# A change to a kernel

A Trainium2 kernel in raw Bass. Each change is traced through the code before it is run; then its result is given, and at the end why.

## The inputs

From the reference program:

~~~python
kernel_name = 'mk_seq_postln_d1_jaxref_r4_f0de2a'
~~~

The reference program's inputs, by name, type and shape:

~~~text
L0_attn_x: float32 [4, 1024, 256]
L0_attn_time_decay: float32 [256]
L0_attn_time_mix_k: float32 [256]
L0_attn_time_mix_v: float32 [256]
L0_attn_time_mix_r: float32 [256]
L0_attn_time_mix_g: float32 [256]
L0_attn_W_r: float32 [256, 256]
L0_attn_W_k: float32 [256, 256]
L0_attn_W_v: float32 [256, 256]
L0_attn_W_g: float32 [256, 256]
L0_attn_W_o: float32 [256, 256]
L0_attn_ln_gamma: float32 [256]
L0_attn_ln_beta: float32 [256]
L0_ffn_w_gate: float32 [704, 256]
L0_ffn_w_up: float32 [704, 256]
L0_ffn_w_down: float32 [256, 704]
~~~

## The kernel

This version passes the check below. Parts that the changes do not touch are left out, as marked.

~~~python
from contextlib import ExitStack
import concourse.bass as bass
from concourse import mybir
F32 = mybir.dt.float32
F32R = mybir.dt.float32r
I32 = mybir.dt.int32
ALU = mybir.AluOpType
ACT = mybir.ActivationFunctionType
AX = mybir.AxisListType
P = 128
B, T, C = 4, 1024, 256
HEADS, D = 16, 16
HID = 704
BLK = 16
KC = C // P
TPB = T // P
MID = P // 2 - 1
NH = (HID + P - 1) // P
HPAD = NH * P
HH = HID // 2
QUADS = HEADS // 4
EPS = 1e-5
TWO_UP = 0x40800000
ROUND_UP = 0x0B400000
ROUND = 1.5 * 2.0 ** 22
BELOW = 1.0 - 2.0 ** -23
R, V, G, K = range(4)
XR = 8
SAFE_DECAY = 1.0
SCAN = 6
LAG_MAX = 7
# ... lines 32 to 38 stand in the diff
        self.b, self.c, self.back = b, c, back
    def count(self, per_tile, more):
        value = self.affine(per_tile * TPB, per_tile * self.c + more)
        return min(value, per_tile * B * TPB) if isinstance(value, int) else value
    def first(self):
        return isinstance(self.b, int) and self.b == 0 and self.c == 0
    def affine(self, per_batch, more):
        return self.b * per_batch + (more + per_batch * self.back)
def wait(eng, sem, value):
    if isinstance(value, int) and value <= 0:
        return
    eng.wait_ge(sem, value)
def tile_at(b, c):
    def tile(lag):
        if isinstance(b, int):
            g = b * TPB + c - lag
            return Tile(g // TPB, g % TPB) if 0 <= g < B * TPB else None
        return Tile(b, (c - lag) % TPB, (c - lag) // TPB)
    return tile
def run_tiles(eng, step, early=None):
    for c in range(TPB):
# ... lines 60 to 62 left out
    with eng.Fori(1, B) as b:
        for c in range(TPB):
# ... lines 65 to 67 left out
def live(n):
    return 0 <= n < NT
def need(eng, sem, tiles, per=1, more=0):
    wait(eng, sem, per * min(tiles, NT) + (more if tiles < NT else 0))
# ... lines 72 to 77 left out
def build(nc, x, time_decay, mix_k, mix_v, mix_r, mix_g, w_r, w_k, w_v, w_g, w_o, gamma, beta,
          w_gate, w_up, w_down, out):
    with ExitStack() as ctx:
        def sb(name, shape, dt=F32):
            return ctx.enter_context(nc.sbuf_tensor(name, shape, dt))[:]
        def sem(name):
            return ctx.enter_context(nc.semaphore(name))
        psum = ctx.enter_context(nc.psum_tensor("psum", [P, 8 * 512], F32))[:]
        B_T, B_O, B_PA, B_PB, B_S0, B_S1, B_GATE, B_UP = (
# ... lines 87 to 90 left out
        turn_bank = (B_UP, B_S1, B_S0, B_GATE)
        down_bank = (B_S0, B_UP, B_S1)
        s_bank = (B_PA, B_PB, B_S0, B_S1)
# ... lines 94 to 106 left out
        tab_decay = sb("tab_decay", [P, KC])
        exceeds = sb("exceeds", [P, KC])
        flag = sb("flag", [P, 1], I32)
        pow_up = sb("pow_up", [P, KC, P // 2])
        inv_up = sb("inv_up", [P, KC])
        pow_t = sb("pow_t", [P, KC, P])
        half_pow = sb("half_pow", [P, KC, P])
        ipow_t = sb("ipow_t", [P, KC, P])
        ipow = sb("ipow", [P, C])
        diag = sb("diag", [P, KC, P])
        half_decay = sb("half_decay", [P, KC, 2 * D])
        gamma_b = sb("gamma_b", [P, C])
        beta_b = sb("beta_b", [P, C])
        proj_t = sb("proj_t", [P, 5, KC, C])
        late = sb("late", [P, 4 * HID + HH])
        gu_in = late[:, 0:2 * NH * C].rearrange("p (i j c) -> p i j c", i=2, j=NH)
        hid, h_grid, h_mag = (late[:, i * HID:(i + 1) * HID] for i in range(3))
        sig_all = late[:, 3 * HID:4 * HID]
        sig_h = sig_all.rearrange("p (a n) -> p a n", a=2)
        late_down = sb("late_down", [P, KC * HID])
# ... lines 127 to 132 stand in the diff
        q_inv = sb("q_inv", [P, 4, HPAD // BLK])
        q_scale = sb("q_scale", [P, 4, HPAD // BLK])
        x_tok = sb("x_tok", [P, XR, C])
        xb = sb("xb", [P, 2, C])
        x_t = sb("x_t", [P, 2, KC, P + 1])
        shift = sb("shift", [P, 2, KC, P])
        mix = sb("mix", [P, 2, 4, KC, P])
        rv = sb("rv", [P, 4, 2, KC, P])
        r_par = sb("r_par", [P, 2, KC, 2, P])
        v_tok = sb("v_tok", [P, 4, C])
        sig_g = sb("sig_g", [P, 2, KC, P])
        gate_pow = sb("gate_pow", [P, 4, KC, P])
        kd = sb("kd", [P, 4, HEADS * 2 * D])
        scores = sb("scores", [P, 2, HEADS, P])
        w_in = scores.rearrange("p a h n -> p (a h n)")[:, 0:5 * KC * C].rearrange(
            "p (i k c) -> p i k c", i=5, k=KC)
        zeros = sb("zeros", [P, P])
        s_half = sb("s_half", [P, KC, 2 * D])
        state = sb("state", [P, 2, KC, 2 * D])
        attn = sb("attn", [P, 2, KC, P])
        u1 = sb("u1", [P, C])
        u = sb("u", [P, C])
        x1 = sb("x1", [P, TPB, C])
# ... lines 156 to 161 left out
        mv = sb("mv", [P, 3, 2])
        veps = sb("veps", [P, 3])
        rstd = sb("rstd", [P, 3])
        nmr = sb("nmr", [P, 3])
# ... lines 166 to 171 left out
        xq = sb("xq", [P, TPB, C])
# ... lines 173 to 178 left out
        td_in, mu_in, ln_in, w_loaded = sem("td_in"), sem("mu_in"), sem("ln_in"), sem("w_loaded")
# ... lines 180 to 198 left out
        h_tr, down_done = sem("h_tr"), sem("down_done")
        x_moved, x_t_ready, rv_ready, v_tok_ready = (
            sem("x_moved"), sem("x_t_ready"), sem("rv_ready"), sem("v_tok_ready"))
        r_par_ready = sem("r_par_ready")
        tanh_ready, x1_ready, x_norm_ready = sem("tanh_ready"), sem("x1_ready"), sem("x_norm_ready")
        x_rstd, y_rstd = sem("x_rstd"), sem("y_rstd")
        x_mean, y_mean = sem("x_mean"), sem("y_mean")
        s_moved, sig_ready, xq_t_ready, h_t_ready = (sem("s_moved"), sem("sig_ready"),
                                                    sem("xq_t_ready"), sem("h_t_ready"))
        s_masked, gate_pow_ready, rstd_ready, rstd2_ready = (
            sem("s_masked"), sem("gate_pow_ready"), sem("rstd_ready"), sem("rstd2_ready"))
        xb_ready, state_ready, xq_ready, hq_ready = (sem("xb_ready"), sem("state_ready"),
                                                    sem("xq_ready"), sem("hq_ready"))
        shifted, mixed, kd_ready, attn_ready, s_half_ready = (
            sem("shifted"), sem("mixed"), sem("kd_ready"), sem("attn_ready"), sem("s_half_ready"))
        ln_step, xquant_step, hid_step, hquant_step, ln2_step = (
            sem("ln_step"), sem("xquant_step"), sem("hid_step"), sem("hquant_step"), sem("ln2_step"))
        y_ready, xq_copied = sem("y_ready"), sem("xq_copied")
        gu_hi_ready, gu_lo_ready, down_moved = (sem("gu_hi_ready"), sem("gu_lo_ready"),
                                               sem("down_moved"))
# ... lines 219 to 224 stand in the diff
        out_rows = out.rearrange("b (c p) f -> (b c) p f", p=P)
        def heads(ap):
            return bass.AP(tensor=ap.tensor, offset=ap.offset,
                           ap=[list(ap.ap[0]), [4 * D, HEADS // 2], [3 * D, 2], [1, D]])
        def kd_pair(slot, pair):
            a = kd[:, slot, 64 * pair:64 * pair + 64]
            return bass.AP(tensor=a.tensor, offset=a.offset,
                           ap=[list(a.ap[0]), [3 * D, 2], [1, D]])
        def blocks(ap, n):
            return ap.rearrange("p (a k) -> p a k", a=n)
        def per_block(ap, n):
            return ap[:, 0:n].unsqueeze(2).broadcast_to([ap.shape[0], n, BLK])
        pieces = [gu_in[:, 0, 0:3].rearrange("p j c -> p (j c)"), gu_in[:, 0, NH - 1],
                  gu_in[:, 0, 3:NH - 1].rearrange("p j c -> p (j c)"),
                  gu_in[:, 1, 0:3].rearrange("p j c -> p (j c)"),
                  gu_in[:, 1, 3:NH - 1].rearrange("p j c -> p (j c)"),
                  down_in[:, 0], down_in[:, 1]]
        blk = ctx.enter_context(nc.Block())
        @blk.sync
        def _(sp):
# ... lines 245 to 256 left out
            for i, m in enumerate(vec):
                sp.dma_start(mu[:, i, :], m.rearrange("(k p) -> p k", p=P),
                             allow_slow_non_contiguous=True).then_inc(mu_in, 16)
# ... lines 260 to 264 left out
            for n in range(-2, NT + DEEP + 1):
                t = n + 2
                if 2 <= t < NT:
                    wait(sp, xb_ready, t + 1 - XR)
                    sp.dma_start(x_tok[:, t % TPB, :], x_rows[t]).then_inc(x_in[t % TPB], 16)
                m = n - DEEP - 1
                if live(m):
                    sp.wait_ge(y_ready, m + 1)
                    sp.dma_start(out_rows[m], y_out[:, m % 2, :]).then_inc(y_stored[m % 2], 16)
            m = NT - 1
            for i in range(2):
                sp.wait_ge(y_stored[i], 16 * B * TPB // 2 + 1)
        @blk.gpsimd
        def _(pool):
# ... lines 279 to 296 left out
            def rstd_of(t, i):
                wait(pool, ln_step if i < 2 else ln2_step, t.count(LN if i < 2 else LN2,
                                                                  (3, 8, 4)[i]))
                if i:
                    wait(pool, x1_ready if i == 1 else y_ready, t.count(1, 0))
                g.tensor_tensor(rstd[:, i:i + 1], veps[:, i:i + 1], neg_half, ALU.pow
                                ).then_inc((rstd_ready, x_rstd, y_rstd)[i], 1)
                if i:
                    ready = x_norm_ready if i == 1 else rstd2_ready
                    wait(pool, (rstd_ready, x_rstd, y_rstd)[i], t.count(1, 1))
                    g.tensor_tensor(nmr[:, i:i + 1], mv[:, i, 0:1], rstd[:, i:i + 1], ALU.mult
                                    ).then_inc((rstd_ready, x_mean, y_mean)[i], 1)
                    wait(pool, (rstd_ready, x_mean, y_mean)[i], t.count(1, 1))
                    g.tensor_tensor(nmr[:, i:i + 1], nmr[:, i:i + 1], minus, ALU.mult
                                    ).then_inc(ready, 1)
            def dequantize(n):
                w = pieces[n]
                rows, cols = w.shape
                a = q_grid[0:rows, n % 2, 0:cols]
                pool.wait_ge(q_step[n % 2], QN * (n // 2 + 1))
                nb = cols // BLK
                g.tensor_tensor(blocks(w, nb), blocks(a, nb),
                                per_block(q_scale[0:rows, n % 4], nb), ALU.mult).then_inc(q_ready, 1)
# ... lines 320 to 323 left out
            def early():
                for n in range(len(pieces)):
                    dequantize(n)
                pad_hidden()
            def step(tile):
                t = tile(0)
                if t is not None:
                    wait(pool, x_t_ready, t.count(1, 1))
                    wait(pool, mixed, t.count(4, -4))
                    g.tensor_tensor(shift[:, t.c % 2], x_t[:, t.c % 2, :, 0:P],
                                    x_t[:, t.c % 2, :, 1:P + 1], ALU.subtract).then_inc(shifted, 1)
                t = tile(4)
                if t is not None:
                    wait(pool, x_in[t.c], t.affine(16, 16))
                    wait(pool, ln_step, t.count(LN, 5 - 2 * LN))
                    g.tensor_tensor(xb[:, t.c % 2], x_tok[:, t.c], beta_b, ALU.add
# ... lines 340 to 345 left out
                if t is not None:
                    wait(pool, hquant_step, t.count(QN, QN))
                    wait(pool, h_tr, t.count(1, -1))
                    nb = HID // BLK
                    g.tensor_tensor(blocks(hq[:, t.c % 2, 0:HID], nb), blocks(h_grid, nb),
                                    per_block(h_scale, nb), ALU.mult).then_inc(hq_ready, 1)
                t = tile(4)
                if t is not None:
                    rstd_of(t, 1)
                    wait(pool, xquant_step, t.count(QN, QN))
                    wait(pool, xq_tr, t.count(1, -1))
                    nb = C // BLK
                    g.tensor_tensor(blocks(xq[:, t.c], nb), blocks(x_grid, nb),
                                    per_block(x_scale, nb), ALU.mult).then_inc(xq_ready, 1)
            def scale_x(m):
                need(pool, xquant_step, m + 1, QN)
                wait(pool, xq_tr, m - TPB + 1)
                nb = C // BLK
                g.tensor_tensor(blocks(xq[:, m % TPB], nb), blocks(x_grid, nb),
                                per_block(x_scale, nb), ALU.mult).then_inc(xq_ready, 1)
            def scale_hidden(m):
                pool.wait_ge(hquant_step, QN * (m + 1))
                wait(pool, h_tr, m - 1)
                nb = HID // BLK
                g.tensor_tensor(blocks(hq[:, m % 2, 0:HID], nb), blocks(h_grid, nb),
                                per_block(h_scale, nb), ALU.mult).then_inc(hq_ready, 1)
            def difference(n):
                pool.wait_ge(x_t_ready, n + 1)
                wait(pool, mixed, 4 * (n - 1))
                g.tensor_tensor(shift[:, n % 2], x_t[:, n % 2, :, 0:P],
                                x_t[:, n % 2, :, 1:P + 1], ALU.subtract).then_inc(shifted, 1)
            def add_beta(p):
                pool.wait_ge(x_in[p % TPB], 16 * (p // TPB + 1))
                wait(pool, norm1_step, N1 * (p - 1))
                g.tensor_tensor(xb[:, p % 2], x_tok[:, p % TPB], beta_b, ALU.add).then_inc(xb_ready, 1)
            def first_rstd(p):
                pool.wait_ge(norm1_step, N1 * p + 3)
                g.tensor_tensor(rstd[:, 0:1], veps[:, 0:1], neg_half, ALU.pow).then_inc(rstd_ready, 1)
            def second_rstd(p):
                pool.wait_ge(norm2_step, N2 * p + 3)
                g.tensor_tensor(rstd[:, 1:2], veps[:, 1:2], neg_half, ALU.pow).then_inc(x_rstd, 1)
            def third_rstd(m):
                pool.wait_ge(norm3_step, N3 * m + 4)
                g.tensor_tensor(rstd[:, 2:3], veps[:, 2:3], neg_half, ALU.pow).then_inc(y_rstd, 1)
            def mask(n, i):
                pool.wait_ge(s_moved, QUADS * n + i + 1)
                q = COPY_ORDER[i]
                a = scores[:, n % 2, 4 * q:4 * q + 4, :]
                g.affine_select(out=a, in_=a, compare_op=ALU.is_ge, fill=0.0, base=0,
                                pattern=[[0, 4], [1, P]], channel_multiplier=-1
                                ).then_inc(s_masked, 1)
            def tiles():
                difference(0)
# ... lines 399 to 405 stand in the diff
                            pool.wait_ge(ln_in, 16 * 2)
                        add_beta(p)
                        first_rstd(p)
                        second_rstd(p)
                    if n == 1:
                        dequantize(4)
                    if n == 2:
                        dequantize(5)
                        dequantize(6)
# ... lines 415 to 427 stand in the diff
            pool.wait_ge(tab_step, TAB)
            def run(general):
                if general:
                    pool.wait_ge(ln_in, 16 * 2)
                    g.memset(half_pow, 0.5).then_inc(pow_reset, 1)
                    run_tiles(pool, step, early)
                else:
                    tiles()
            pool.wait_ge(flag_ready, 2)
            either_path(pool, flag, run)
        @blk.scalar
        def _(act):
            s = nc.scalar
            for w, i in ((w_r, 0), (w_v, 1), (w_g, 2), (w_k, 3), (w_o, 4)):
                act.dma_start(w_in[:, i], w.rearrange("(m p) c -> p m c", p=P)).then_inc(w_loaded, 16)
            act.wait_ge(td_in, 16)
            s.activation(edecay, td, ACT.Exp).then_inc(edecay_done, 1)
            act.wait_ge(edecay_done, 1)
            s.activation(decay, edecay, ACT.Exp, scale=-1.0).then_inc(decay_done, 1)
            act.wait_ge(exceeds_ready, 2)
            s.activation(tab_decay, edecay_min, ACT.Exp, scale=-1.0).then_inc(decay_done, 1)
# ... lines 449 to 459 left out
            for p in range(4):
                rows = slice(32 * p, 32 * p + 32)
                s.copy(half_decay[rows], B_S0[rows, 0:C].rearrange("p (k n) -> p k n", k=KC)[:, :, rows]
# ... lines 463 to 492 left out
            def normalised(dst, src, i, sem):
                s.activation(dst, src, ACT.Identity, bias=nmr[:, i:i + 1], scale=rstd[:, i:i + 1]
                             ).then_inc(sem, 1)
            def step(tile):
# ... lines 497 to 506 left out
                if t is not None:
# ... lines 508 to 512 left out
                    s.activation(sig_g[:, t.c % 2], B_PB[:, 0:256].rearrange("p (k n) -> p k n", k=KC),
                                 ACT.Tanh, scale=0.5).then_inc(tanh_ready, 1)
                t = tile(7)
                if t is not None:
                    wait(act, rstd2_ready, t.count(1, 1))
                    wait(act, y_stored[t.c % 2], t.affine(16 * TPB // 2, 16 * (t.c // 2) + 1))
                    normalised(y_out[:, t.c % 2], u2, 2, y_ready)
# ... lines 520 to 523 left out
                if t is not None:
                    wait(act, h_tr, t.count(1, 1))
                    wait(act, down_done, t.count(1, -1))
# ... lines 527 to 536 left out
                if t is not None:
# ... lines 538 to 540 left out
                    wait(act, xquant_step, t.count(QN, 4 - 4 * QN))
                    normalised(x1[:, t.c], u, 1, x1_ready)
# ... lines 543 to 545 left out
            def copy_x(n):
# ... lines 547 to 551 left out
                prev = x_t[:, n % 2, :, 2:3] if n % TPB == 0 else x_t[:, (n + 1) % 2, :, P:P + 1]
# ... lines 553 to 562 left out
            def split_r(n):
                wait(act, s_done, QUADS * (n - 1))
                for par in range(2):
                    s.activation(r_par[:, n % 2, :, par], B_PA[:, 0:C].rearrange("p (k n) -> p k n", k=KC),
                                 ACT.Copy, scale=parity[:, par:par + 1]).then_inc(r_par_ready, 1)
            def tanh_g(n):
                act.wait_ge(g_k_done, n + 1)
                wait(act, gate_pow_ready, n - 1)
                s.activation(sig_g[:, n % 2], B_PB[:, 0:C].rearrange("p (k n) -> p k n", k=KC),
                             ACT.Tanh, scale=0.5).then_inc(tanh_ready, 1)
            def copy_v(n):
                act.wait_ge(v_tr, n + 1)
                wait(act, u_done, n - 3)
                s.copy(v_tok[:, n % 4], B_T[:, 0:C]).then_inc(v_tok_ready, 1)
            def copy_scores(n, i):
                q = COPY_ORDER[i]
                act.wait_ge(s_done, QUADS * n + q + 1)
                wait(act, o_done, n - 1)
                s.copy(scores[:, n % 2, 4 * q:4 * q + 4, :], s_bank[q].rearrange("p (h n) -> p h n", h=4)
                       ).then_inc(s_moved, 1)
            def silu(m):
                act.wait_ge(gu_done, m + 1)
                wait(act, hid_step, m)
                s.activation(sig_all, gate_out, ACT.Silu).then_inc(sig_ready, 1)
            def copy_hidden(m):
                act.wait_ge(h_tr, m + 1)
                wait(act, down_done, m - 1)
                s.copy(hq_t[:, m % 2, 0:4], B_PA.rearrange("p (h n) -> p h n", h=4)
                       ).then_inc(h_t_ready, 1)
                s.copy(hq_t[:, m % 2, 4:6], B_PB[:, 0:256].rearrange("p (h n) -> p h n", h=2)
                       ).then_inc(h_t_ready, 1)
            def low_x(m):
                act.wait_ge(xq_less, m + 1)
# ... lines 596 to 611 stand in the diff
                        copy_r_v(n)
                    if live(n - 2):
                        high_x(n - 2)
                    if live(n):
                        split_r(n)
                    if live(n - 2):
# ... lines 618 to 623 stand in the diff
                    if n == 3:
                        for i in range(3):
                            move_down(i)
                    if live(n):
                        copy_v(n)
                    if live(n - 1):
                        normalise_x(n - 1)
                    if live(n):
                        for i in range(QUADS):
                            copy_scores(n, i)
# ... lines 634 to 645 stand in the diff
                else:
                    tiles()
            act.wait_ge(flag_ready, 2)
            either_path(act, flag, run)
        @blk.tensor
        def _(pe):
            t_ = nc.tensor
            def transpose_x(t):
                wait(pe, x_in[t.c], t.affine(16, 16))
                wait(pe, x_moved, t.count(1, 0))
                wait(pe, v_tok_ready, t.count(1, -1))
                wait(pe, xq_t_ready, t.count(1, -5))
                for k in range(KC):
                    mm = t_.transpose(B_T[:, k * P:(k + 1) * P],
                                      x_tok[:, t.c, k * P:(k + 1) * P], ident)
                mm.then_inc(x_tr, 1)
            pe.wait_ge(const_step, 6)
            pe.wait_ge(exceeds_ready, 1)
            t_.matmul(B_PB[0:1, 0:KC], ones[:, 0:1], exceeds, start=True, stop=True
                      ).then_inc(exceeds_sum, 1)
# ... lines 666 to 670 left out
            for k in range(KC):
                mm = t_.matmul(B_S0[:, k * P:(k + 1) * P], block, diag[:, k],
# ... lines 673 to 741 left out
            def project_k(dst, slot):
                for k in range(KC):
                    mm = t_.matmul(dst, mix[:, slot, K, k], proj_t[:, K, k],
# ... lines 745 to 761 left out
            def spread_heads(t):
                for hf in range(KC):
                    with pe.Fori(0, D) as j:
                        wait(pe, rv_ready, t.count(1, 1))
                        pe.wait_ge(scan_step, t.count(SCAN * KC * D, SCAN * D * hf) + SCAN * j + 2)
                        for b, i in ((B_S0, 1), (B_S1, 0)):
                            mm = t_.matmul(b[:, 0:P], select, rv[:, t.c % 4, i, hf], start=True, stop=True)
                        mm.then_inc(spread, 1)
            def step(tile):
# ... lines 771 to 790 left out
                if t is not None:
# ... lines 792 to 797 left out
                    project(B_PA, t.c % 2, R)
                    project(B_PA[:, C:2 * C], t.c % 2, V).then_inc(r_v_done, 1)
                    project(B_PB, t.c % 2, G)
                    project(B_PB[:, C:2 * C], t.c % 2, K).then_inc(g_k_done, 1)
# ... lines 802 to 825 left out
                if t is not None:
# ... lines 827 to 831 left out
                    mm.then_inc(down_done, 1)
            def turn_x(n):
                pe.wait_ge(x_in[n % TPB], 16 * (n // TPB + 1))
                pe.wait_ge(v_tok_ready, n)
                turned(B_T, x_tok[:, n % TPB]).then_inc(x_tr, 1)
            def down(m):
                pe.wait_ge(h_t_ready, 2 * (m + 1))
                need(pe, s_moved, m + DEEP, QUADS)
                wait(pe, norm3_step, N3 * (m - 1) + 1)
                for j in range(NH):
                    mm = t_.matmul(B_S0[:, 0:C], hq_t[:, m % 2, j], down_t[:, j],
                                   start=(j == 0), stop=(j == NH - 1))
                mm.then_inc(down_done, 1)
            def sums(p):
                b, c = p // TPB, p % TPB
# ... lines 847 to 849 left out
                wait(pe, s_half_ready, (TPB - 1) * b + c)
# ... lines 851 to 858 left out
                if c:
                    pe.wait_ge(state_ready, (TPB - 1) * b + c)
# ... lines 861 to 872 left out
            def outs(p):
                pe.wait_ge(s_masked, QUADS * (p + 1))
                for i in range(4):
                    hf, par = i // 2, i % 2
                    for q in range(QUADS):
                        h = 8 * hf + 2 * q + par
                        mm = t_.matmul(B_O[32 * q:32 * q + 32, hf * P:(hf + 1) * P],
                                       kd[:, p % 4, 32 * h:32 * h + 32], scores[:, p % 2, 4 * q + i],
                                       start=(p % TPB == 0 and i == 0), stop=(par == 1),
                                       skip_group_check=True)
                mm.then_inc(o_done, 1)
            def scores_of(n):
# ... lines 885 to 888 left out
                wait(pe, norm3_step, N3 * (n - DEEP) + 1)
# ... lines 890 to 892 left out
                if n < DEEP:
# ... lines 894 to 909 left out
            def turn_quantised(m):
                for k in range(KC):
                    mm = t_.matmul(B_T[:, k * P:(k + 1) * P], xq[:, m % TPB, k * P:(k + 1) * P], ident,
# ... lines 913 to 919 left out
            def tiles():
                for n in range(NT + DEEP):
                    p, m2, m3 = n - 1, n - 2, n - 3
                    if live(n - DEEP):
                        down(n - DEEP)
# ... lines 925 to 927 left out
                    if live(n):
# ... lines 929 to 931 left out
                        project(B_PA, n % 2, R)
                    if live(p):
                        pe.wait_ge(attn_ready, p + 1)
                        wait(pe, hid_step, min(m2, NT))
# ... lines 936 to 938 left out
                    if live(n):
                        project(B_PA[:, C:2 * C], n % 2, V).then_inc(r_v_done, 1)
# ... lines 941 to 946 left out
                    if live(n):
                        pe.wait_ge(mixed, 4 * n + 4)
                        wait(pe, s_moved, QUADS * (n - 1) + 2)
                        project(B_PB, n % 2, G)
# ... lines 951 to 962 left out
                    if live(m2):
                        need(pe, norm1_step, p, N1, 4)
# ... lines 965 to 976 left out
                    if n == 1:
                        for i in range(4, 8):
                            if turn_bank[i % 4] is B_GATE:
                                pe.wait_ge(norm1_step, 4)
# ... lines 981 to 987 left out
                    if live(m3):
                        pe.wait_ge(hq_ready, m3 + 1)
                        need(pe, s_moved, n, QUADS, 2)
                        wait(pe, h_t_ready, 2 * m3)
                        hidden_turned(m3 % 2).then_inc(h_tr, 1)
# ... lines 993 to 1003 left out
        def _(dve):
# ... lines 1005 to 1007 left out
            def chained(ins, sem, value):
                ins.then_inc(sem, 1)
                wait(dve, sem, value)
            def grid(k, src, dst, nb, scale, inv, mag, sem, at):
                rows = src.shape[0]
                s3, d3, m = blocks(src, nb), blocks(dst, nb), mag[0:rows, 0:nb * BLK]
                sc, iv = scale[0:rows, 0:nb], inv[0:rows, 0:nb]
# ... lines 1015 to 1018 left out
                elif k == 1:
                    ins = v.tensor_scalar(sc, sc, 1.0 / 6.0, 1e-12, ALU.mult, ALU.max)
                elif k == 2:
                    ins = v.reciprocal(iv, sc)
                elif k == 3:
                    ins = v.scalar_tensor_tensor(d3, s3, -BELOW, per_block(inv[0:rows], nb),
                                                 ALU.mult, ALU.mult)
# ... lines 1026 to 1028 left out
                elif k == 5:
                    ins = v.scalar_tensor_tensor(dst, m, ROUND, dst, ALU.max, ALU.add)
# ... lines 1031 to 1042 left out
            v.tensor_reduce(parity, first, AX.X, ALU.add).then_inc(tab_step, 1)
# ... lines 1044 to 1047 left out
            for k in range(KC):
                v.tensor_tensor_scan(pow_up[:, k], tab_decay[:, k:k + 1].broadcast_to([P, P // 2]),
                                     zeros[:, 0:P // 2], 1.0, ALU.mult, ALU.add
# ... lines 1051 to 1053 left out
            for k in range(KC):
                v.tensor_tensor_scan(pow_t[:, k], tab_decay[:, k:k + 1].broadcast_to([P, P]),
                                     zeros, inv_up[:, k:k + 1], ALU.mult, ALU.add
# ... lines 1057 to 1059 left out
            v.tensor_scalar(half_pow, pow_t, 0.5, None, ALU.mult).then_inc(tab_step, 1)
            for k in range(KC):
                v.tensor_scalar(diag[:, k], ident, pow_up[:, k, P // 2 - 1:P // 2], None, ALU.mult
                                ).then_inc(tab_step, 1)
            v.tensor_scalar(minus_ident, ident, -1.0, None, ALU.mult).then_inc(tab_step, 1)
            def quantize(n, k):
# ... lines 1066 to 1079 left out
                grid(k, w, q_grid[0:rows, n % 2, 0:cols], cols // BLK, q_scale[:, n % 4],
                     q_inv[:, n % 4], q_mag[:, n % 2], q_step[n % 2], lambda i: QN * (n // 2) + i)
            def weights(*ns):
                for k in range(QN):
# ... lines 1084 to 1099 left out
            def norm(k, src, n, sem, t, first):
# ... lines 1101 to 1104 left out
                elif k == 1:
                    settle_dve(n)
                    v.bn_aggr(mv[:, n], stats[:, n]).then_inc(sem, 1)
                else:
                    v.tensor_scalar(veps[:, n:n + 1], mv[:, n, 1:2], EPS, None, ALU.add
                                    ).then_inc(sem, 1)
            def scan_heads(t):
# ... lines 1112 to 1114 left out
                for hf in range(KC):
# ... lines 1116 to 1118 left out
                    with dve.Fori(0, D) as j:
# ... lines 1120 to 1124 left out
                        v.tensor_scalar(select, block, select_row[:, bass.ds(j, 1)], None, ALU.mult
                                        ).then_inc(scan_step, 1)
                        dve.wait_ge(spread, t.count(KC * D, hf * D) + j + 1)
                        v.tensor_tensor(scan_kv, kd[:, t.c % 4, hf * P:(hf + 1) * P], B_S0[:, 0:P],
                                        ALU.mult).then_inc(scan_step, 1)
                        dve.wait_ge(scan_step, done + SCAN * j + 3)
                        settle_dve(3)
                        v.tensor_tensor_scan(scan_state, decay[:, hf:hf + 1].broadcast_to([P, P]),
                                             scan_kv, carry, ALU.mult, ALU.add
                                             ).then_inc(scan_step, 1)
                        dve.wait_ge(scan_step, done + SCAN * j + 4)
                        v.tensor_tensor(scan_out, scan_state, B_S1[:, 0:P], ALU.mult
# ... lines 1137 to 1139 left out
                        v.tensor_tensor(scan_sum[:, hf], scan_sum[:, hf], scan_out, ALU.add
                                        ).then_inc(scan_step, 1)
            def step(tile):
# ... lines 1143 to 1145 left out
                def mix_of(i):
# ... lines 1147 to 1152 left out
                    for k in range(KC):
                        ins = v.scalar_tensor_tensor(
                            mix[:, t0.c % 2, i, k], shift[:, t0.c % 2, k], mu[:, i, k:k + 1],
                            x_t[:, t0.c % 2, k, 1:P + 1], ALU.mult, ALU.add)
                    ins.then_inc(mixed, 1)
                def xgrid(k):
# ... lines 1159 to 1163 left out
                    grid(k, x1[:, tx.c], x_grid, C // BLK, x_scale, x_inv, x_mag, xquant_step,
                         lambda i: tx.count(QN, i))
                def hgrid(k):
# ... lines 1167 to 1171 left out
                    grid(k, hid, h_grid, HID // BLK, h_scale, h_inv, h_mag, hquant_step,
                         lambda i: t6.count(QN, i))
# ... lines 1174 to 1183 left out
                def norm3(k):
                    if t7 is not None:
                        if k == 0:
                            wait(dve, ln2_step, t7.count(LN2, 1))
                        norm(k, u2, 2, ln2_step, t7, 2)
                def gated(i):
                    if t5 is None:
                        return
                    if i == 0:
                        wait(dve, hquant_step, t5.count(QN, 0))
                    wait(dve, sig_ready, t5.count(2, i + 1))
                    v.tensor_tensor(hid[:, i * HH:(i + 1) * HH], sig_h[:, i], B_UP[:, 0:HH], ALU.mult
                                    ).then_inc(hid_step, 1)
                if t4 is not None:
# ... lines 1198 to 1201 left out
                    v.tensor_tensor(attn[:, t4.c % 2], scan_sum, gate_pow[:, t4.c % 4], ALU.mult
# ... lines 1203 to 1205 left out
                if t7 is not None:
                    wait(dve, down_done, t7.count(1, 1))
                    wait(dve, y_ready, t7.count(1, 0))
                    v.tensor_tensor(u2, B_PA[:, 0:C], x1[:, t7.c], ALU.add).then_inc(ln2_step, 1)
# ... lines 1210 to 1224 left out
                if t4 is not None:
                    v.scalar_tensor_tensor(u1, B_GATE[:, 0:C], mv[:, 0, 0:1], gamma_b,
                                           ALU.subtract, ALU.mult).then_inc(ln_step, 1)
                hgrid(4)
                if t4 is not None:
# ... lines 1230 to 1233 left out
                    v.scalar_tensor_tensor(u, u1, rstd[:, 0:1], xb[:, t4.c % 2], ALU.mult, ALU.add
                                           ).then_inc(ln_step, 1)
                if t1 is not None:
# ... lines 1237 to 1241 left out
                    v.scalar_tensor_tensor(gate_pow[:, t1.c % 4], sig_g[:, t1.c % 2], 1.0, half_pow,
                                           ALU.add, ALU.mult).then_inc(gate_pow_ready, 1)
# ... lines 1244 to 1249 left out
                mix_of(R)
                mix_of(V)
                mix_of(G)
                mix_of(K)
                for k in range(QN):
                    xgrid(k)
                gated(1)
            def mix_in(n, i):
                if i == 0:
                    dve.wait_ge(shifted, n + 1)
                    wait(dve, r_v_done, n - 1)
                    wait(dve, g_k_done, n - 1)
                for k in range(KC):
                    ins = v.scalar_tensor_tensor(
                        mix[:, n % 2, i, k], shift[:, n % 2, k], mu[:, i, k:k + 1],
                        x_t[:, n % 2, k, 1:P + 1], ALU.mult, ALU.add)
                ins.then_inc(mixed, 1)
            def keys(n):
# ... lines 1268 to 1270 left out
                v.tensor_tensor(heads(kd[:, n % 4]),
                                B_PB[:, C:2 * C].rearrange("p (a b i) -> p a b i", b=2, i=D),
                                ipow.rearrange("p (a b i) -> p a b i", b=2, i=D), ALU.mult
                                ).then_inc(kd_ready, 1)
            def gate_power(n):
                dve.wait_ge(tanh_ready, n + 1)
                v.scalar_tensor_tensor(gate_pow[:, n % 4], sig_g[:, n % 2], 1.0, half_pow,
                                       ALU.add, ALU.mult).then_inc(gate_pow_ready, 1)
            def gated_out(p):
                dve.wait_ge(o_done, p + 1)
                dve.wait_ge(gate_pow_ready, p + 1)
                wait(dve, wo_done, p - 1)
                v.tensor_tensor(attn[:, p % 2], B_O[:, 0:256].rearrange("p (k n) -> p k n", k=KC),
                                gate_pow[:, p % 4], ALU.mult).then_inc(attn_ready, 1)
            def state_half(p):
                b, c = p // TPB, p % TPB
                wait(dve, state_ready, (TPB - 1) * b + c)
                part = B_O[:, 256:256 + 4 * D].rearrange("p (k n) -> p k n", k=KC)
                v.tensor_tensor(s_half, part, half_decay, ALU.mult).then_inc(s_half_ready, 1)
            def state_next(p):
                dve.wait_ge(s_half_ready, (TPB - 1) * (p // TPB) + p % TPB + 1)
                v.tensor_tensor(state[:, (p + 1) % 2], s_half, half_decay, ALU.mult
                                ).then_inc(state_ready, 1)
            def statistics(src, i, sem):
                v.bn_stats(stats[:, i], src).then_inc(sem, 1)
            def moments(i, sem, value, alone):
                dve.wait_ge(sem, value)
                if alone:
                    settle_dve(i)
                v.bn_aggr(mv[:, i], stats[:, i]).then_inc(sem, 1)
# ... lines 1301 to 1310 stand in the diff
                if k == 0:
                    dve.wait_ge(hid_step, m + 1)
                    wait(dve, hq_ready, m)
                grid(k, hid, h_grid, HID // BLK, h_scale, h_inv, h_mag, hquant_step,
                     lambda i: QN * m + i)
            def xstep(p, k):
                if not live(p):
                    return
                if k == 0:
                    dve.wait_ge(x1_done, p + 1)
                    wait(dve, xq_ready, p)
                grid(k, x1[:, p % TPB], x_grid, C // BLK, x_scale, x_inv, x_mag, xquant_step,
                     lambda i: QN * p + i)
            def between(n, i):
                if n == 1:
                    quantize(4, i)
                if n == 2:
                    quantize(5, i)
                    quantize(6, i)
            def tiles():
                for n in range(NT + DEEP):
                    p, m3, m4 = n - 1, n - 3, n - DEEP
# ... lines 1333 to 1382 stand in the diff
                        dve.wait_ge(xb_ready, p + 1)
                        wait(dve, x1_done, p)
                        v.scalar_tensor_tensor(u, u1, rstd[:, 0:1], xb[:, p % 2], ALU.mult, ALU.add
                                               ).then_inc(norm1_step, 1)
# ... lines 1387 to 1430 stand in the diff
                    dve.wait_ge(select_step, 1)
                    v.memset(scan_sum, 0.0).then_inc(scan_step, 1)
                    run_tiles(dve, step, early)
                else:
                    tiles()
            dve.wait_ge(flag_ready, 2)
            either_path(dve, flag, run)
_INS = ["L0_attn_x", "L0_attn_time_decay", "L0_attn_time_mix_k", "L0_attn_time_mix_v",
        "L0_attn_time_mix_r", "L0_attn_time_mix_g", "L0_attn_W_r", "L0_attn_W_k", "L0_attn_W_v",
        "L0_attn_W_g", "L0_attn_W_o", "L0_attn_ln_gamma", "L0_attn_ln_beta", "L0_ffn_w_gate",
        "L0_ffn_w_up", "L0_ffn_w_down"]
_OUTS = [((B, T, C), "float32")]
def kernel(**inputs):
    import numpy as _np
    import concourse.bacc as _bacc
    from concourse import mybir as _mybir
    from concourse.bass_utils import run_bass_kernel_spmd as _run
    nc = _bacc.Bacc("TRN2", target_bir_lowering=False, num_devices=1)
    arrays, args = {}, []
    for name in _INS:
# ... lines 1451 to 1460 left out
~~~

## The check

Each version is built for the chip and then run in the instruction-level simulator with its race detector on. The run must end, and the outputs must be finite and agree with the reference within bounds. A version can fail by a data race, a semaphore race, a deadlock, NaN or inf, wrong values, a read of memory that it has not written, or a refusal by the build. The simulator fills memory that was never written with NaN and refuses most reads of bytes that still belong to an earlier tile.

## Change 1, to the kernel above

~~~diff
--- before.py
+++ after.py
@@ -32,7 +32,7 @@
 DEEP = 4
 NT = B * TPB
 TAB, LN, LN2, QN = 12, 8, 4, 7
-N1, N2, N3 = 5, 4, 5
+N1, N2, N3 = 5, 3, 4
 COPY_ORDER = (0, 1, 3, 2)
 class Tile:
     def __init__(self, b, c, back=0):
@@ -127,6 +127,7 @@
         down_in = late_down.rearrange("p (m n) -> p m n", m=KC)
         y_out = late_down[:, 2 * C:4 * C].rearrange("p (a n) -> p a n", a=2)
         u2 = late_down[:, 4 * C:5 * C]
+        y_sum = sb("y_sum", [P, 2, C])
         gu_hi = sb("gu_hi", [P, KC, 2 * HID], F32R)
         gu_lo = sb("gu_lo", [P, KC, 2 * HID], F32R)
         down_t = sb("down_t", [P, NH, C])
@@ -219,6 +220,7 @@
         norm1_step, norm2_step, norm3_step = (
             sem("norm1_step"), sem("norm2_step"), sem("norm3_step"))
         x1_done, xq_less = sem("x1_done"), sem("xq_less")
+        x_shift, y_shift = sem("x_shift"), sem("y_shift")
         x_in = [sem(f"x_in{i}") for i in range(XR)]
         y_stored = [sem(f"y_stored{i}") for i in range(2)]
         x_rows = x.rearrange("b (c p) f -> (b c) p f", p=P)
@@ -399,7 +401,7 @@
                 for n in range(NT + DEEP):
                     p = n - 1
                     if n == 0:
-                        for i in range(4):
+                        for i in range(3):
                             dequantize(i)
                     if live(p):
                         if p == 0:
@@ -415,13 +417,15 @@
                         pad_hidden()
                     if live(n - 3):
                         scale_hidden(n - 3)
+                    if live(n - DEEP):
+                        third_rstd(n - DEEP)
                     if live(n):
                         for i in range(QUADS):
                             mask(n, i)
-                    if live(n - DEEP):
-                        third_rstd(n - DEEP)
                     if live(n + 1):
                         difference(n + 1)
+                    if n == 0:
+                        dequantize(3)
                     if live(p):
                         scale_x(p)
             pool.wait_ge(zeroed, 2)
@@ -596,16 +600,25 @@
                 wait(act, gu_done, m - 1)
                 s.copy(xq_lo[:, m % 2], B_T[:, 0:C].rearrange("p (k n) -> p k n", k=KC)
                        ).then_inc(xq_t_ready, 1)
+            def bias(i, moments, value, rsem, rvalue, shift):
+                act.wait_ge(moments, value)
+                s.activation(nmr[:, i:i + 1], mv[:, i, 0:1], ACT.Copy, scale=-1.0).then_inc(shift, 1)
+                act.wait_ge(rsem, rvalue)
+                act.wait_ge(shift, 2 * rvalue - 1)
+                s.activation(nmr[:, i:i + 1], nmr[:, i:i + 1], ACT.Copy, scale=rstd[:, i:i + 1]
+                             ).then_inc(shift, 1)
             def normalise_x(p):
-                act.wait_ge(norm2_step, N2 * (p + 1))
+                bias(1, norm2_step, N2 * p + 2, x_rstd, p + 1, x_shift)
+                act.wait_ge(x_shift, 2 * (p + 1))
                 wait(act, norm3_step, N3 * (p - TPB) + 1)
                 normalised(x1[:, p % TPB], u, 1, x1_done)
             def normalise_y(m):
-                act.wait_ge(norm3_step, N3 * (m + 1))
+                bias(2, norm3_step, N3 * m + 3, y_rstd, m + 1, y_shift)
+                act.wait_ge(y_shift, 2 * (m + 1))
                 act.wait_ge(y_stored[m % 2], 16 * (m // 2) + 1)
-                normalised(y_out[:, m % 2], u2, 2, y_ready)
+                normalised(y_out[:, m % 2], y_sum[:, m % 2], 2, y_ready)
             def tiles():
-                for n in range(NT + DEEP):
+                for n in range(NT + DEEP + 1):
                     if live(n - 3):
                         silu(n - 3)
                     if live(n):
@@ -618,6 +631,8 @@
                         low_x(n - 2)
                     if live(n):
                         tanh_g(n)
+                    if live(n - DEEP - 1):
+                        normalise_y(n - DEEP - 1)
                     if n == 0:
                         for i in range(4):
                             high_part(i)
@@ -634,12 +649,10 @@
                     if n == 1:
                         for i in range(4, 8):
                             high_part(i)
+                    if live(n - 3):
+                        copy_hidden(n - 3)
                     if live(n + 1):
                         copy_x(n + 1)
-                    if live(n - 3):
-                        copy_hidden(n - 3)
-                    if live(n - DEEP):
-                        normalise_y(n - DEEP)
             def run(general):
                 if general:
                     run_tiles(act, step, early)
@@ -1301,10 +1314,6 @@
             def steady(i, sem, value):
                 dve.wait_ge(sem, value)
                 v.tensor_scalar(veps[:, i:i + 1], mv[:, i, 1:2], EPS, None, ALU.add).then_inc(sem, 1)
-            def minus_mean(i, rsem, rvalue, sem):
-                dve.wait_ge(rsem, rvalue)
-                v.scalar_tensor_tensor(nmr[:, i:i + 1], mv[:, i, 0:1], -1.0, rstd[:, i:i + 1],
-                                       ALU.mult, ALU.mult).then_inc(sem, 1)
             def hstep(m, k):
                 if not live(m):
                     return
@@ -1333,50 +1342,50 @@
                     drain = not live(n)
                     if n == 0:
                         weights(0, 1)
+                        dve.wait_ge(mu_in, 16 * 4)
                     if n == 2:
                         for i in range(4, 8):
                             low_part(i)
+                    if live(n):
+                        mix_in(n, R)
+                        mix_in(n, V)
                     if live(m3):
                         dve.wait_ge(sig_ready, m3 + 1)
                         v.tensor_tensor(hid, sig_all, up_out, ALU.mult).then_inc(hid_step, 1)
                     hstep(m3, 0)
                     if live(n):
-                        mix_in(n, R)
+                        mix_in(n, G)
                     hstep(m3, 1)
-                    if live(n):
-                        mix_in(n, V)
                     hstep(m3, 2)
+                    if live(m4):
+                        dve.wait_ge(down_done, m4 + 1)
+                        wait(dve, y_ready, m4 - 1)
+                        v.tensor_tensor(y_sum[:, m4 % 2], B_S0[:, 0:C], x1[:, m4 % TPB], ALU.add
+                                        ).then_inc(norm3_step, 1)
                     hstep(m3, 3)
                     if live(p):
                         gated_out(p)
                         if p % TPB != TPB - 1:
                             state_half(p)
-                    if live(m4):
-                        dve.wait_ge(down_done, m4 + 1)
-                        wait(dve, y_ready, m4)
-                        v.tensor_tensor(u2, B_S0[:, 0:C], x1[:, m4 % TPB], ALU.add
-                                        ).then_inc(norm3_step, 1)
+                    if live(n):
+                        mix_in(n, K)
                     hstep(m3, 4)
-                    if live(n):
-                        mix_in(n, G)
                     between(n, 0)
                     between(n, 1)
                     if live(p):
                         dve.wait_ge(wo_done, p + 1)
                         statistics(B_GATE[:, 0:C], 0, norm1_step)
-                    if live(n):
-                        mix_in(n, K)
-                    if live(p):
-                        moments(0, norm1_step, N1 * p + 1, drain)
+                        moments(0, norm1_step, N1 * p + 1, True)
                         steady(0, norm1_step, N1 * p + 2)
                     if n == 0:
                         weights(2)
-                    hstep(m3, 5)
                     if live(p):
                         if p == 0:
                             dve.wait_ge(ln_in, 16 * 2)
                         v.scalar_tensor_tensor(u1, B_GATE[:, 0:C], mv[:, 0, 0:1], gamma_b,
                                                ALU.subtract, ALU.mult).then_inc(norm1_step, 1)
+                    hstep(m3, 5)
+                    if live(p):
                         between(n, 2)
                         dve.wait_ge(norm1_step, N1 * p + 4)
                         dve.wait_ge(rstd_ready, p + 1)
@@ -1387,44 +1396,36 @@
                         between(n, 3)
                         dve.wait_ge(norm1_step, N1 * p + 5)
                         statistics(u, 1, norm2_step)
+                        moments(1, norm2_step, N2 * p + 1, True)
+                        steady(1, norm2_step, N2 * p + 2)
                     if live(n):
                         keys(n)
-                    if live(p):
-                        moments(1, norm2_step, N2 * p + 1, drain)
-                        steady(1, norm2_step, N2 * p + 2)
                     hstep(m3, 6)
                     between(n, 4)
                     if live(m4):
                         dve.wait_ge(norm3_step, N3 * m4 + 1)
-                        statistics(u2, 2, norm3_step)
-                    if live(n):
-                        gate_power(n)
-                    if live(p):
-                        minus_mean(1, x_rstd, p + 1, norm2_step)
-                    if live(m4):
-                        moments(2, norm3_step, N3 * m4 + 2, drain)
+                        statistics(y_sum[:, m4 % 2], 2, norm3_step)
+                        wait(dve, y_shift, 2 * m4)
+                        moments(2, norm3_step, N3 * m4 + 2, True)
+                        steady(2, norm3_step, N3 * m4 + 3)
                     if live(p) and p % TPB != TPB - 1:
                         state_next(p)
-                    if live(m4):
-                        steady(2, norm3_step, N3 * m4 + 3)
+                    if live(n):
+                        gate_power(n)
                     between(n, 5)
                     between(n, 6)
-                    for k in range(4):
-                        xstep(p, k)
-                    if live(m4):
-                        minus_mean(2, y_rstd, m4 + 1, norm3_step)
-                    for k in range(4, QN):
+                    for k in range(QN):
                         xstep(p, k)
                     if n == 0:
                         for i in range(4):
                             low_part(i)
                         weights(3)
-            dve.wait_ge(mu_in, 16 * 4)
             dve.wait_ge(zeroed, 2)
             dve.wait_ge(tabs_moved, 5)
             def run(general):
                 if general:
                     dve.wait_ge(ln_in, 16 * 2)
+                    dve.wait_ge(mu_in, 16 * 4)
                     dve.wait_ge(w_tr, 5)
                     v.tensor_reduce(select_row, ident.rearrange("p (h j) -> p j h", j=D), AX.X,
                                     ALU.add).then_inc(select_step, 1)
~~~

### Trace

1. Hunks in order.
 - N2 4→3, N3 5→4.
 - New SBUF `y_sum` [P, 2, C], 2 KiB per partition; new semaphores `x_shift`, `y_shift`.
 - Pool: `dequantize(3)` moves to the end of trip 0; `third_rstd(n - DEEP)` moves ahead of `mask`.
 - Act: new `bias` writes `nmr`; `normalise_y` reads `y_sum`, runs one trip later, right after `tanh_g(n)`; `copy_hidden` goes before `copy_x`; the loop gains a trip.
 - DVE: `minus_mean` removed; mix, hstep, statistics and moments reordered; the tail sum goes into `y_sum[:, m4 % 2]` behind `y_ready >= m4 - 1`; `wait(dve, y_shift, 2 * m4)` added; the `mu_in` wait moves.

2. Counts. norm1 increments: statistics, moments, steady, u1, u = 5, unchanged. norm2: statistics, moments, steady = 3; `second_rstd` waits N2*p+3. norm3: add, statistics, moments, steady = 4; `third_rstd` waits N3*m+4. `bias` waits N2*p+2 and N3*m+3, the moments. PE waits `N3 * (m - 1) + 1` and `N3 * (n - DEEP) + 1` still name the add that reads B_S0. All agree.

3. Startup. Does `dequantize(3)` behind `difference(1)` close a cycle? `difference(1)` needs `x_t_ready` 2, from `copy_x(1)` at the end of act trip 0, after `high_part(0..3)`. DVE runs `low_part(0..3)` before `weights(3)`, so in the unchanged DVE tail those parts already precede piece 3. The turning code is left out, but the printed order shows no need for piece 3 there. `mu_in` is waited for in both paths before the first mix. No cycle is visible.

4. Loop hang? DVE trip n needs `y_shift` 2*m4. Take n=5, m4=1: it needs 2, both from act's `normalise_y(0)` in trip 5. That waits norm3_step 3 and y_rstd 1, both produced from trip 4 work, and follows `tanh_g(5)`, whose projection needs mix K of trip 5, issued earlier on DVE. Pool's `third_rstd(1)` waits norm3_step 8 before `mask(5)`; nothing printed on DVE before that steady needs mask(5). The last y, m=31, is handled by act at n=36, inside range(37). SP already runs to that trip. It advances.

5. `bias` operands: ACT Copy on [P,1] with an immediate scale, then with a [P,1] scale, all in SBUF. The ScalarE page of the Trainium skill allows immediate or per-partition pointer scale. The read of `nmr` after its write on the same engine has `act.wait_ge(shift, 2 * rvalue - 1)`: p=0 gives 1, p=7 gives 15. The final activation waits for 2*(p+1). Both are closed.

6. The x side: can DVE overwrite `mv[:, 1]` or `veps[:, 1]`, or pool `rstd[:, 1]`, while act still uses tile p-1? Before writing `u` for p, DVE has `wait(dve, x1_done, p)`, which is the completion of the final activation for p-1. It follows both bias steps and x_rstd p. Moments and steady for p come after, and `second_rstd(p)` after steady. All of these are ordered.

7. `y_sum`: slot m%2 is rewritten for m+2 after `y_ready >= m + 1`, so the reader of m is finished. Act's read of tile m follows norm3_step 4m+3. The data buffer is sound.

8. `mv[:, 2]`, `veps[:, 2]`: moments for m4 follow y_shift 2*m4, meaning both bias activations of m4-1 completed; the second had waited y_rstd m4, so pool's read of veps is done. Both closed.

9. `rstd[:, 2]`. Its readers for tile m4-1 are the second bias activation and the final one: `normalised(y_out[:, m % 2], y_sum[:, m % 2], 2, y_ready)`, with `scale=rstd[:, i:i + 1]`. The next writer is pool's `third_rstd(m4)`, behind only `norm3_step, N3 * m + 4`. Does that cover the final read? Numbers for m4=1, n=5:
 - act: second bias activation, y_shift=2; then waits y_shift 2 and y_stored[0] >= 1; then the final activation reads rstd[:,2], y_ready=1.
 - DVE: y_sum add waits `y_ready, 0`, so nothing; y_shift 2 is met before the final activation runs; moments, steady, norm3_step=8.
 - pool: wait 8, writes rstd[:,2] for tile 1.
 No y_ready 1 appears on this chain. The removed code had `wait(dve, y_ready, m4)` before u2, which carried exactly this edge; doubling the buffer weakened it to m4-1 while `rstd` kept one slot.

10. Is there another path from act past that activation to pool? After `normalise_y` in trip n act issues copy_v(n), normalise_x(n-1), copy_scores(n), copy_hidden, copy_x(n+1). Pool before `third_rstd(n-4)` waits: x_in, norm1_step, norm2_step 3p+3, hquant_step, h_tr n-4, and in trip n-1 s_moved 4n and x_t_ready n+1 (both act trip n-1). DVE before steady(2) waits sig_ready n-2 (start of act trip n), down_done (its h_t_ready and s_moved come from trip n-1), o_done, wo_done n, x1_done n-1 (trip n-1), y_shift. `keys(n)` has left-out waits, but it reads B_PB after projection. PE's printed waits before those products name only act trip n-1 or earlier items of trip n. None of the printed lines names copy_v(n) or later before this point.

11. A middle trip, n=20, m4=16: act's final activation for 15 also waits `y_stored[1] >= 16 * 7 + 1`, an output DMA. A slow store holds the read of rstd while y_shift 32 has already released DVE, then pool. Tile 15 would be scaled with the reciprocal deviation of tile 16. In ordinary timing act is usually first, since DVE still has moments and steady to do, so values may come out right; the order is missing all the same.

12. `nmr[:, 2]` is written and read only by act in this path. `y_out` keeps its y_stored wait. `copy_hidden` before `copy_x` needs h_tr, which PE issues from hq_ready of the same trip. Pool's scale_hidden(n-3) is before third_rstd, so that does not hang either.

13. Weighing. Counts, hang conditions, the x side and `y_sum` hold on the printed lines. An open place is the WAR on `rstd[:, 2:3]`: act's final y activation for m-1 against pool's `pow` for m, unordered from m=1 on. A detector that follows semaphore order should report it, before any wrong value. The residual doubt is a left-out wait, or a detector that sees only accesses overlapping in time. The forecast is a data race.

Verdict before the run: it fails with a data race (chance of passing: 27 in 100).

### Result

The version failed with a data race.

~~~text
RaceCondition: Single-core race (core 0)
WRITE(rstd) without proper synchronization with prior op READ(rstd) which is Activation instruction #121, but this WRITE is only synchronized with Activation instructions through #120.
Prior Instruction I-1921 : ACT Activation wait:S[y_stored0]>=1 out=[dt.float32@late_down_set+512:[[1408, 128], [1, 256]]] in=[dt.float32@y_sum_set:[[512, 128], [1, 256]], dt.float32@nmr_set+2:[[3, 128], [1, 1]], dt.float32@rstd_set+2:[[3, 128], [1, 1]], 0] func=ActivationFunctionType.Identity  update:S[y_ready]++1
Current Instruction I-339 :  PL TensorTensor wait:S[norm3_step]>=8 out=[dt.float32@rstd_set+2:[[3, 128], [1, 1]]] in=[dt.float32@veps_set+2:[[3, 128], [1, 1]], dt.float32@neg_half_set:[[1, 128], [1, 1]]] op=AluOpType.pow  update:S[y_rstd]++1
~~~

## Trying a fix

Steps 9 to 11 found it: the read is act's final y activation for tile 0 (`y_ready`), the write pool's `third_rstd(1)` at `norm3_step` 8. Putting `y_ready >= m4` before DVE's moments passes the edge to pool and also covers act's `nmr` rewrite.

~~~diff
--- before.py
+++ after.py
@@ -1406,5 +1406,5 @@
                         dve.wait_ge(norm3_step, N3 * m4 + 1)
                         statistics(y_sum[:, m4 % 2], 2, norm3_step)
-                        wait(dve, y_shift, 2 * m4)
+                        wait(dve, y_ready, m4)
                         moments(2, norm3_step, N3 * m4 + 2, True)
                         steady(2, norm3_step, N3 * m4 + 3)
~~~

Each `y_ready` increment follows act's wait for both `y_shift` steps, so `mv` and `veps` stay covered, and `norm3_step` now carries the final read to pool. The buffered sum keeps its `m4 - 1` wait. The new dependence adds only the final activation and its `y_stored` wait; that store concerns tile m4-3, issued in an earlier trip, so no cycle is visible. A second fault behind the first message is the main risk. Chance of passing: 80 in 100.

The patched version passed the check.

The pass confirms that the `y_ready` wait before the moments orders the final read before Pool's write; the patched version was not run on a chip. It cures the fault. It gives up the overlap of DVE's moments and steady with ScalarE's final activation and its `y_stored` wait. The same wait inside `third_rstd` would keep that overlap, but it was not tried, and the `nmr` rewrite would then rest on ScalarE's own order.

## Why change 1 failed

The rule is that another engine may rewrite a one-slot operand only after every earlier read of it has completed, and a semaphore wait, direct or through a chain of waits, must carry that order. It comes from the message and from the architecture page of the Trainium skill: engines synchronise only through semaphores.

Before the change, `wait(dve, y_ready, m4)` before the sum carried that edge for every one-slot operand of ScalarE's final activation.

A chip has the same missing order. If a slow output store holds the final activation, tile m-1 can be scaled with tile m's value (not run).

The trace in hindsight. The forecast was right, and step 9 decided it with the pair that the message reports. Step 10 searched for another path from ScalarE to Pool and leaned on unprinted waits, among them those of `keys`. The result settles that doubt for the first pair, since the detector found the write synchronised only up to the activation before the final one. Step 3 rested on left-out turning code; its startup order is supported by the patched version, which keeps it. Step 11's "act is usually first" is a guess about timing, and its slow-store case is not run.

To carry over. When a buffer is doubled and its reuse wait is relaxed by one tile, list every single-slot operand that the old wait also protected, here `rstd[:, 2:3]` among others, and check that some chain of waits still orders each of its readers before the next write. A semaphore raised by an earlier instruction of the same helper, here `y_shift`, does not cover a later read.
